# A change to a kernel

A Trainium2 kernel in Tile for eight cores. Each change is traced through the code before it is run; then its result is given, and at the end why.

## The inputs

From the reference program:

~~~python
kernel_name = 'mk_adj_preln_d2_adj_512_130db9'
_drawn_inputs = setup_float32
def setup_float32(seed: int = 0):
    np.random.seed(seed)
    _w = jnp.asarray
    def _rec_inputs():
        import jax
        import jax.numpy as jnp
        _gk = jax.random.key(0)
        x = 7.22e-05 + 1 * jax.random.normal(jax.random.fold_in(_gk, 1), (64, 256, 512), jnp.float32)
        _a = jax.random.bernoulli(jax.random.fold_in(_gk, 2), 0.125, (64, 256, 256))
        _a = jnp.logical_or(_a, jnp.swapaxes(_a, -1, -2))
        _a = jnp.logical_or(_a, jnp.eye(256, dtype=bool))
        _af = _a.astype(jnp.float32)
        _af = _af * jax.random.uniform(jax.random.fold_in(_gk, 3), (64, 256, 256), jnp.float32, 0.05, 1)
        adj = _af
        return x, adj
    x, adj = _rec_inputs()
    def _L0_gnn_setup():
        import jax, jax.numpy as jnp
        import numpy as np
        B, N, D = (8, 2048, 512)
        key = jax.random.key(0)
        ks = jax.random.split(key, 8)
        scale = 0.5 / np.sqrt(D)
        x = jax.random.normal(ks[0], (B, N, D), dtype=jnp.float32)
        adj = jax.random.uniform(ks[1], (B, N, N), dtype=jnp.float32)
        Wq_w = jax.random.normal(ks[2], (D, D), dtype=jnp.float32) * scale
        Wk_w = jax.random.normal(ks[3], (D, D), dtype=jnp.float32) * scale
        Wv_w = jax.random.normal(ks[4], (D, D), dtype=jnp.float32) * scale
        Wq_b = jnp.zeros((D,), dtype=jnp.float32)
        Wk_b = jnp.zeros((D,), dtype=jnp.float32)
        Wv_b = jnp.zeros((D,), dtype=jnp.float32)
        return {'x': x, 'adj': adj, 'Wq_w': Wq_w, 'Wq_b': Wq_b, 'Wk_w': Wk_w, 'Wk_b': Wk_b, 'Wv_w': Wv_w, 'Wv_b': Wv_b}
    _L0_gnn_all = _L0_gnn_setup()
    _L0_gnn_in = {k: v for k, v in _L0_gnn_all.items() if k in ('Wq_w', 'Wq_b', 'Wk_w', 'Wk_b', 'Wv_w', 'Wv_b', )}
    del _L0_gnn_all
    def _L1_gnn_setup():
        import jax, jax.numpy as jnp
        import numpy as np
        EPS = 1e-06
        key = jax.random.key(0)
        k1, k2, k3 = jax.random.split(key, 3)
        B, N, F, O = (8, 4096, 512, 512)
        x = jax.random.normal(k1, (B, N, F), dtype=jnp.float32)
        adj = jax.random.uniform(k2, (B, N, N), dtype=jnp.float32)
        W = jax.random.normal(k3, (O, 2 * F), dtype=jnp.float32) * (1.0 / np.sqrt(2 * F))
        return {'x': x, 'adj': adj, 'W': W}
    _L1_gnn_all = _L1_gnn_setup()
    _L1_gnn_in = {k: v for k, v in _L1_gnn_all.items() if k in ('W', )}
    del _L1_gnn_all
    return {
        "x": x,
        "adj": adj,
        "L0_gnn_Wq_w": _L0_gnn_in["Wq_w"],
        "L0_gnn_Wq_b": _L0_gnn_in["Wq_b"],
        "L0_gnn_Wk_w": _L0_gnn_in["Wk_w"],
        "L0_gnn_Wk_b": _L0_gnn_in["Wk_b"],
        "L0_gnn_Wv_w": _L0_gnn_in["Wv_w"],
        "L0_gnn_Wv_b": _L0_gnn_in["Wv_b"],
        "L1_gnn_W": _L1_gnn_in["W"],
    }
def setup_float32(seed=0):
    import zlib
    import numpy as np
    out = dict(_drawn_inputs(seed))
    spreads = {'L0_gnn_Wq_b': (0.0, 0.1), 'L0_gnn_Wk_b': (0.0, 0.1), 'L0_gnn_Wv_b': (0.0, 0.1)}
    factors = {}
    for name, (base, spread) in spreads.items():
        noise = np.random.default_rng([zlib.crc32(name.encode()), seed]).standard_normal(out[name].shape)
        drawn = base * np.exp(spread * noise) if base else spread * noise
        out[name] = jnp.asarray(drawn.astype(out[name].dtype))
    for name, factor in factors.items():
        out[name] = (out[name] * factor).astype(out[name].dtype)
    return out
def setup_inputs():
    return {k: jnp.asarray(v).astype(jnp.bfloat16) for k, v in setup_float32(0).items()}
~~~

## The kernel

This version passes the check below.

~~~python
import math
from concourse import mybir
from concourse.bass import MemoryType
from concourse.libnrt import (
    PhysicalAddress,
    get_dma_mask_from_physical,
    logical_to_physical_core_id,
)
from concourse.masks import make_identity
BF = mybir.dt.bfloat16
F32 = mybir.dt.float32
ACT = mybir.ActivationFunctionType
ALU = mybir.AluOpType
AX = mybir.AxisListType
NG = 8
LN_SCALE = 2.0**-40
P = 128
def input_shard_spec():
    s = ("core_a", "core_b", "hbm")
    return {"x": (s, None, None), "adj": (s, None, None)}
def kernel(tc, ins, outs):
    nc = tc.nc
    x, adj = ins["x"], ins["adj"]
    out = outs[0]
    groups = [list(range(8))]
    with (
        tc.tile_pool(name="const", bufs=1) as cpool,
        tc.tile_pool(name="inp", bufs=1) as ipool,
        tc.tile_pool(name="work", bufs=2) as wpool,
        tc.tile_pool(name="small", bufs=3) as spool,
        tc.tile_pool(name="mm", bufs=6, space=MemoryType.PSUM) as mpool,
        tc.tile_pool(name="tp", bufs=2, space=MemoryType.PSUM) as tpool,
    ):
        xs = [ipool.tile([P, 2, 512], BF, name=f"x{g}") for g in range(NG)]
        x0h = [xs[0][:, t] for t in range(2)]
        wk = [cpool.tile([P, 1, 512], BF, name=f"wk{i}") for i in range(2)]
        wk.append(wpool.tile([P, 2, 512], BF, tag="hT1", bufs=6, name="wk2"))
        wq = [cpool.tile([P, 1, 512], BF, name=f"wq{i}") for i in range(2)]
        wq.append(wpool.tile([P, 2, 512], BF, tag="hT1", bufs=6, name="wq2"))
        wvT = cpool.tile([P, 4, 512], BF, name="wvT")
        wT = cpool.tile([P, 8, 512], BF, name="wT")
        aTs = cpool.tile([P, 2, NG * 256], BF, name="aTs")
        bq = cpool.tile([P, 4], BF, name="bq")
        bv = cpool.tile([P, 512], BF, name="bv")
        def load_x(eng, g):
            eng.dma_start(out=xs[g][:], in_=x[g].rearrange("(t p) d -> p t d", p=P))
        wqd = ins["L0_gnn_Wq_w"][:, :].rearrange("(c p) d -> p c d", p=P)
        wkd = ins["L0_gnn_Wk_w"][:, :].rearrange("(c p) d -> p c d", p=P)
        E = mybir.EngineType
        with tc.manual_schedule(engines={E.SP, E.Activation}):
            x0d = x[0].rearrange("(t p) d -> p t d", p=P)
            for o in range(4):
                i, u = min(o, 2), o // 3
                nc.scalar.dma_start(out=wk[i][:, u], in_=wkd[:, o])
                nc.sync.dma_start(out=wq[i][:, u], in_=wqd[:, o])
                if o == 0:
                    nc.sync.dma_start(out=x0h[0], in_=x0d[:, 0])
                    nc.scalar.dma_start(out=x0h[1], in_=x0d[:, 1])
            nc.scalar.preload_act_table_set("natural_log_exp_and_others")
            for hf in range(2):
                nc.sync.dma_start_transpose(out=wvT[:, 2 * hf : 2 * hf + 2], in_=ins["L0_gnn_Wv_w"][:, hf * 256 : hf * 256 + 256])
            load_x(nc.sync, 1)
            nc.sync.dma_start(out=bv[:], in_=ins["L0_gnn_Wv_b"][:].rearrange("(o d) -> o d", o=1).to_broadcast([P, 512]))
            nc.sync.dma_start(out=bq[:], in_=ins["L0_gnn_Wq_b"][:].rearrange("(c p) -> p c", p=P),
                                allow_slow_non_contiguous=True)
            load_x(nc.sync, 2)
            nc.sync.dma_start_transpose(out=aTs[:], in_=adj[:].rearrange("g i j -> (g i) j"))
            for g in range(3, NG):
                load_x(nc.sync, g)
        ident = cpool.tile([P, P], BF, name="ident")
        make_identity(nc, ident[:])
        ones = cpool.tile([P, 1], BF, name="ones")
        nc.vector.memset(ones[:], 1.0)
        lnb = cpool.tile([P, 1], F32, name="lnb")
        nc.vector.memset(lnb[:], 1e-5 * LN_SCALE)
        expb = cpool.tile([P, 1], F32, name="expb")
        nc.vector.memset(expb[:], -20.0 * math.log(2.0))
        rounds = [(g, t) for g in range(NG - 2) for t in range(2)]
        recv = [ipool.tile([P, NG - 1, 512], BF, name=f"recv{g}_{t}") for g, t in rounds]
        pieces = [(g, t, ch) for g in range(NG - 2, NG) for t in range(2) for ch in range(2)]
        part = {p: ipool.tile([P, NG, 256], BF, name="part{}_{}_{}".format(*p)) for p in pieces}
        shared = [r[:] for r in recv] + [part[p][:, 1:] for p in pieces]
        osb = xs
        adn = {4: wq[0][:, 0, :], 5: wq[1][:, 0, :], 6: wk[0][:, 0, :], 7: wk[1][:, 0, :]}
        adn = {g: a.rearrange("p (t j) -> p t j", t=2) for g, a in adn.items()}
        def load_adn(g):
            nc.sync.dma_start(out=adn[g], in_=adj[g].rearrange("(t p) j -> p t j", p=P))
        def degrees(g):
            s = st[g]
            for n in ("deg", "rdeg"):
                s[n] = spool.tile([P, 2], F32, tag=n, name=n)
            if g in adn:
                nc.vector.tensor_reduce(out=s["deg"][:], in_=adn[g], op=ALU.add, axis=AX.X)
                nc.vector.tensor_scalar(s["deg"][:], s["deg"][:], 1e-6, None, ALU.max)
            else:
                nc.vector.tensor_scalar(s["deg"][:], s["dps"][:, 2:4], 1e-6, None, ALU.max)
            nc.vector.reciprocal(s["rdeg"][:], s["deg"][:])
        M = cpool.tile([P, 4, 512], BF, name="M")
        cvec = cpool.tile([P, 4], F32, name="cvec")
        st = [{} for _ in range(NG)]
        def aT(g, k, t):
            o = g * 256 + t * P
            return aTs[:, k, o : o + P]
        def rstd_of(mv, tag):
            rstd = spool.tile([P, 2], F32, tag=f"rs{tag}", bufs=2)
            nc.scalar.activation(rstd[:], mv[:, :, 1], ACT.Ln, bias=lnb[:], scale=LN_SCALE)
            nc.scalar.activation(rstd[:], rstd[:], ACT.Exp, bias=expb[:], scale=-0.5)
            return rstd
        def neg_mean(mv, rstd, tag):
            nmr = spool.tile([P, 2], F32, tag=f"nm{tag}", bufs=2)
            nc.vector.scalar_tensor_tensor(nmr[:], mv[:, :, 0], -1.0, rstd[:], ALU.mult, ALU.mult)
            return nmr
        def ln1_bn(g, t):
            s = st[g]
            if t == 0:
                s["sb1"] = spool.tile([P, 2, 6], F32, tag="st1", bufs=2, name="sb1")
                s["mv"] = spool.tile([P, 2, 2], F32, tag="mv1", bufs=2, name="mv1")
            nc.vector.bn_stats(s["sb1"][:, t, :], xs[g][:, t, :])
        def ln1_ag(g):
            for t in range(2):
                nc.vector.bn_aggr(st[g]["mv"][:, t, :], st[g]["sb1"][:, t, :])
        def ln1_rstd(g):
            st[g]["rstd"] = rstd_of(st[g]["mv"], "1")
        def ln1_b(g):
            s = st[g]
            s["nmr"] = neg_mean(s["mv"], s["rstd"], "1")
        def ln1_relu(g, t):
            s = st[g]
            if t == 0:
                s["h"] = wpool.tile([P, 2, 512], BF, tag="h1", name="h1")
            c = slice(t, t + 1)
            nc.scalar.activation(s["h"][:, t, :], xs[g][:, t, :], ACT.Relu, bias=s["nmr"][:, c], scale=s["rstd"][:, c])
        def relu1_dve(g, t):
            s = st[g]
            if "h" not in s:
                s["h"] = wpool.tile([P, 2, 512], BF, tag="h1", name="h1")
            c = slice(t, t + 1)
            h = s["h"][:, t, :]
            nc.vector.tensor_scalar(h, xs[g][:, t, :], s["rstd"][:, c], s["nmr"][:, c], ALU.mult, ALU.add)
            nc.vector.tensor_scalar(h, h, 0.0, None, ALU.max)
        def ln1_c(g):
            ln1_relu(g, 0)
            ln1_relu(g, 1)
        def transpose_h(h, tag, bufs):
            hT = wpool.tile([P, 2, 4, P], BF, tag=f"hT{tag}", bufs=bufs, name=f"hT{tag}")
            ps = tpool.tile([P, 2, 4, P], BF, tag="tp", name="tps")
            for t in range(2):
                for c in range(4):
                    nc.tensor.transpose(ps[:, t, c, :], h[:, t, c * P : (c + 1) * P], ident[:])
            nc.vector.tensor_copy(hT[:], ps[:])
            return hT
        def t1(g):
            st[g]["hT"] = transpose_h(st[g]["h"], "1", 6)
        def t1_halves(g):
            hT = st[g]["hT"] = wpool.tile([P, 2, 4, P], BF, tag="hT1", bufs=6, name="hT1")
            for t in range(2):
                ps = tpool.tile([P, 4, P], BF, tag="tp", name="tps")
                for c in range(4):
                    nc.tensor.transpose(ps[:, c, :], st[g]["h"][:, t, c * P : (c + 1) * P], ident[:])
                nc.vector.tensor_copy(hT[:, t], ps[:])
        def t1_dma(g):
            hT = st[g]["hT"] = wpool.tile([P, 2, 4, P], BF, tag="hT1", bufs=6, name="hT1")
            nc.sync.dma_start_transpose(out=hT[:].rearrange("p t c n -> p (t c) n"), in_=st[g]["h"][:].rearrange("p t d -> p (t d)"))
        def gproj_pe(g, hf):
            hT = st[g]["hT"]
            if hf == 0:
                st[g]["GT"] = wpool.tile([P, 4, 256], BF, tag="GT", name="GT")
            ps = st[g]["pg", hf] = mpool.tile([P, 2, 256], F32, tag="mm", name="pg")
            for e in range(2):
                d2 = hf * 2 + e
                for c in range(4):
                    nc.tensor.matmul(ps[:, e, :], M[:, c, d2 * P : (d2 + 1) * P], hT[:, :, c, :], start=(c == 0), stop=(c == 3))
        def gproj_ev(g, hf):
            for e in range(2):
                gproj_ev1(g, hf * 2 + e)
        def gproj_ev1(g, d2):
            nc.scalar.activation(st[g]["GT"][:, d2, :], st[g]["pg", d2 // 2][:, d2 % 2, :], ACT.Identity, bias=cvec[:, d2 : d2 + 1])
        def gproj(g):
            for hf in range(2):
                gproj_pe(g, hf)
                gproj_ev(g, hf)
        def vproj_pe(g, t):
            hT = st[g]["hT"]
            if t == 0:
                st[g]["V"] = wpool.tile([P, 2, 512], BF, tag="V", name="V")
            ps = st[g]["pv", t] = mpool.tile([P, 512], F32, tag="mm", name="pv")
            for c in range(4):
                nc.tensor.matmul(ps[:], hT[:, t, c, :], wvT[:, c, :], start=(c == 0), stop=(c == 3))
        def vproj_ev(g, t):
            nc.vector.tensor_tensor(st[g]["V"][:, t, :], st[g]["pv", t][:], bv[:], ALU.add)
        def vproj(g):
            for t in range(2):
                vproj_pe(g, t)
                vproj_ev(g, t)
        def scores_pe(g):
            hT, GT = st[g]["hT"], st[g]["GT"]
            ps = st[g]["ps"] = mpool.tile([P, 2, 256], F32, tag="mm", name="ps")
            for t in range(2):
                for c in range(4):
                    nc.tensor.matmul(ps[:, t, :], hT[:, t, c, :], GT[:, c, :], start=(c == 0), stop=(c == 3))
        def scores_ev(g):
            scores_exp(g)
            scores_mul(g)
        def scores_exp(g):
            E_ = st[g]["E"] = wpool.tile([P, 2, 256], BF, tag="E", name="E")
            PT = st[g]["PT"] = wpool.tile([P, 2, 256], BF, tag="PT", name="PT")
            nc.scalar.activation(E_[:], st[g]["ps"][:], ACT.Exp)
        def scores_mul(g):
            E_, PT = st[g]["E"], st[g]["PT"]
            nc.vector.tensor_tensor(PT[:], E_[:], aTs[:, :, g * 256 : (g + 1) * 256], ALU.mult)
        def scores(g):
            scores_pe(g)
            scores_ev(g)
        def attend_pe(g):
            s = st[g]
            PT, V = s["PT"], s["V"]
            dps = s["dps"] = tpool.tile([P, 4], F32, tag="tp", name="dps")
            for n in ("rden", "rs2", "rsd", "nm2"):
                s[n] = spool.tile([P, 2], F32, tag=n, name=n)
            s["sb2"] = spool.tile([P, 2, 6], F32, tag="st2", name="sb2")
            s["mv2"] = spool.tile([P, 2, 2], F32, tag="mv2", name="mv2")
            s["h2"] = wpool.tile([P, 2, 512], BF, tag="h2", name="h2")
            if g not in adn:
                for t in range(2):
                    for k in range(2):
                        nc.tensor.matmul(dps[:, 2 + t : 3 + t], aT(g, k, t), ones[:], start=(k == 0), stop=(k == 1))
            for t in range(2):
                for k in range(2):
                    nc.tensor.matmul(dps[:, t : t + 1], PT[:, k, t * P : (t + 1) * P], ones[:], start=(k == 0), stop=(k == 1))
            s["pa"] = []
            for t in range(2):
                ps = mpool.tile([P, 512], F32, tag="mm", name="pa")
                s["pa"].append(ps)
                for k in range(2):
                    nc.tensor.matmul(ps[:], PT[:, k, t * P : (t + 1) * P], V[:, k, :], start=(k == 0), stop=(k == 1))
        def attend_den(g):
            s = st[g]
            nc.vector.reciprocal(s["rden"][:], s["dps"][:, 0:2])
            if g not in adn:
                degrees(g)
        def x1_of(g, t):
            s = st[g]
            nc.vector.scalar_tensor_tensor(xs[g][:, t, :], s["pa"][t][:], s["rden"][:, t : t + 1], xs[g][:, t, :], ALU.mult, ALU.add)
        def stats2(g, t):
            s = st[g]
            nc.vector.bn_stats(s["sb2"][:, t, :], xs[g][:, t, :])
            nc.vector.bn_aggr(s["mv2"][:, t, :], s["sb2"][:, t, :])
        def rstd2(g, t):
            rs = st[g]["rs2"][:, t : t + 1]
            nc.scalar.activation(rs, st[g]["mv2"][:, t, 1:2], ACT.Ln, bias=lnb[:], scale=LN_SCALE)
            nc.scalar.activation(rs, rs, ACT.Exp, bias=expb[:], scale=-0.5)
        def scales2(g, t):
            s = st[g]
            c = slice(t, t + 1)
            nc.vector.tensor_tensor(s["rsd"][:, c], s["rs2"][:, c], s["deg"][:, c], ALU.mult)
            nc.vector.scalar_tensor_tensor(s["nm2"][:, c], s["mv2"][:, t, 0:1], -1.0, s["rsd"][:, c], ALU.mult, ALU.mult)
        def relu2(g, t, cols=slice(0, 512)):
            s = st[g]
            c = slice(t, t + 1)
            nc.scalar.activation(s["h2"][:, t, cols], xs[g][:, t, cols], ACT.Relu, bias=s["nm2"][:, c], scale=s["rsd"][:, c])
        def relu2_dve(g, t, cols):
            s = st[g]
            c = slice(t, t + 1)
            h = s["h2"][:, t, cols]
            nc.vector.tensor_scalar(h, xs[g][:, t, cols], s["rsd"][:, c], s["nm2"][:, c], ALU.mult, ALU.add)
            nc.vector.tensor_scalar(h, h, 0.0, None, ALU.max)
        def t2_half(g, t):
            s = st[g]
            if t == 0:
                s["h2T"] = wpool.tile([P, 2, 4, P], BF, tag="hT2", name="hT2")
            ps = tpool.tile([P, 4, P], BF, tag="tp", name="tps")
            for c in range(4):
                nc.tensor.transpose(ps[:, c, :], s["h2"][:, t, c * P : (c + 1) * P], ident[:])
            nc.vector.tensor_copy(s["h2T"][:, t], ps[:])
        def t2(g):
            st[g]["h2T"] = transpose_h(st[g]["h2"], "2", 2)
        def ln2_early(g, late=lambda: None, between=lambda: None):
            x1_of(g, 0)
            stats2(g, 0)
            rstd2(g, 0)
            x1_of(g, 1)
            stats2(g, 1)
            rstd2(g, 1)
            scales2(g, 0)
            relu2(g, 0)
            late()
            between()
            scales2(g, 1)
            relu2_dve(g, 1, slice(0, 512))
            t2_dma(g)
        def ln2_late(g):
            x1_of(g, 0)
            stats2(g, 0)
            rstd2(g, 0)
            x1_of(g, 1)
            stats2(g, 1)
            out_relu(g - 1, 0)
            rstd2(g, 1)
            scales2(g, 0)
            relu2(g, 0)
            out_add(g - 1, 0)
            out_relu(g - 1, 1)
            scales2(g, 1)
            relu2(g, 1)
            out_add(g - 1, 1)
        def t2_dma(g):
            hT = st[g]["h2T"] = wpool.tile([P, 2, 4, P], BF, tag="hT2", name="hT2")
            nc.sync.dma_start_transpose(out=hT[:].rearrange("p t c n -> p (t c) n"), in_=st[g]["h2"][:].rearrange("p t d -> p (t d)"))
        def uproj_half(g, t):
            s = st[g]
            if t == 0:
                s["U"] = wpool.tile([P, 2, 512], BF, tag="U", name="U")
            ps = mpool.tile([P, 512], F32, tag="mm", name="pu")
            for c in range(4):
                nc.tensor.matmul(ps[:], s["h2T"][:, t, c, :], wT[:, 4 + c, :], start=(c == 0), stop=(c == 3))
            nc.scalar.activation(s["U"][:, t, :], ps[:], ACT.Copy, scale=s["rdeg"][:, t : t + 1])
        def outp1(g, ts=(0, 1)):
            hT = st[g]["h2T"]
            for t in ts:
                ps = st[g]["po", t] = mpool.tile([P, 512], F32, tag="mm", name="po")
                for c in range(4):
                    nc.tensor.matmul(ps[:], hT[:, t, c, :], wT[:, c, :], start=(c == 0), stop=False)
        def outp2_mm(g, ts=(0, 1)):
            s = st[g]
            for t in ts:
                ps = s["po", t]
                for k in range(2):
                    nc.tensor.matmul(ps[:], aT(g, k, t), s["U"][:, k, :], start=False, stop=(k == 1))
        def out_relu(g, t):
            s = st[g]
            r = s["r", t] = wpool.tile([P, 512], BF, tag="r", name="r")
            nc.scalar.activation(r[:], s["po", t][:], ACT.Relu, scale=s["rdeg"][:, t : t + 1])
        def out_add(g, t):
            nc.vector.tensor_tensor(osb[g][:, t, :], st[g]["r", t][:], xs[g][:, t, :], ALU.add)
        warm = wpool.tile([P, 512], BF, tag="E", name="warm")
        nc.vector.memset(warm[:], 0.0)
        def warm_up(n):
            ps = tpool.tile([P, 512], F32, tag="tp")
            for _ in range(n):
                nc.tensor.matmul(ps[:], warm[:, 0:P], warm[:], start=True, stop=True)
        def agg_weights(g):
            aTd = st[g]["aTd"] = wpool.tile([P, 2, 256], BF, tag="E", name="aTd")
            for k in range(2):
                nc.vector.tensor_scalar(aTd[:, k, :], aTs[:, k, g * 256 : (g + 1) * 256], st[g]["rdeg"][:, k : k + 1], None, ALU.mult)
        def agg(g):
            s = st[g]
            aggT = s["aggT"] = wpool.tile([P, 4, 256], BF, tag="U", name="aggT")
            for hf in range(2):
                ps = mpool.tile([P, 2, 256], F32, tag="mm", name="pagg")
                for e in range(2):
                    c = 2 * hf + e
                    for k in range(2):
                        nc.tensor.matmul(ps[:, e, :], s["h2"][:, k, c * P : (c + 1) * P], s["aTd"][:, k, :], start=(k == 0), stop=(k == 1))
                if not hf:
                    nc.vector.tensor_copy(aggT[:, 2 * hf : 2 * hf + 2, :], ps[:])
                else:
                    nc.scalar.copy(aggT[:, 2 * hf : 2 * hf + 2, :], ps[:])
        def piece_a(g, t, ch):
            s = st[g]
            ps = s["pp", t, ch] = mpool.tile([P, 256], F32, tag="mm", name="pp")
            for c in range(4):
                nc.tensor.matmul(ps[:], s["h2T"][:, t, c, :], wT[:, c, ch * 256 : (ch + 1) * 256], start=(c == 0), stop=False)
        def piece_b(g, t, ch):
            s = st[g]
            for c in range(4):
                nc.tensor.matmul(s["pp", t, ch][:], s["aggT"][:, c, t * P : (t + 1) * P], wT[:, 4 + c, ch * 256 : (ch + 1) * 256],
                                 start=False, stop=(c == 3))
        def piece_relu(g, t, ch):
            s = st[g]
            r = s["r", t, ch] = wpool.tile([P, 256], BF, tag="r", name="rp")
            nc.scalar.activation(r[:], s["pp", t, ch][:], ACT.Relu, scale=s["rdeg"][:, t : t + 1])
        def piece_add(g, t, ch):
            nc.vector.tensor_tensor(part[g, t, ch][:, 0, :], st[g]["r", t, ch][:], xs[g][:, t, ch * 256 : (ch + 1) * 256], ALU.add)
        pms = []
        def weights_m(os, c1s=range(4)):
            if not pms:
                pms.extend(mpool.tile([P, 512], F32, tag="mm", name="pm") for _ in range(4))
            pss = pms
            for o in os:
                for c1 in c1s:
                    nc.tensor.matmul(pss[c1][:], wq[min(o, 2)][:, o // 3, c1 * P : (c1 + 1) * P], wk[min(o, 2)][:, o // 3, :], start=(o == 0), stop=(o == 3))
        def weights_m_evict(c1s):
            for c1 in c1s:
                nc.scalar.copy(M[:, c1, :], pms[c1][:])
        def weights_c():
            ps = tpool.tile([P, 4], F32, tag="tp")
            for c in range(4):
                for o in range(4):
                    nc.tensor.matmul(ps[:, c : c + 1], wk[min(o, 2)][:, o // 3, c * P : (c + 1) * P], bq[:, o : o + 1], start=(o == 0), stop=(o == 3))
            nc.vector.tensor_copy(cvec[:], ps[:])
        def iteration(g, first=None, second=None, before=None):
            scores(g)
            if first is not None:
                ln1_bn(first, 1)
                ln1_ag(first)
            uproj_half(g - 1, 0)
            if before is not None:
                if g == 2:
                    ln1_relu(before, 0)
                else:
                    ln1_relu(before, 1)
                    t1_dma(before)
            if first is not None:
                ln1_rstd(first)
            uproj_half(g - 1, 1)
            if before is not None and g == 2:
                relu1_dve(before, 1)
                t1_dma(before)
            if first is not None:
                ln1_b(first)
                ln1_relu(first, 0)
                if g > 2:
                    ln1_relu(first, 1)
                    t1_dma(first)
            if g == 4:
                degrees(g)
            attend_pe(g)
            attend_den(g)
            outp1(g - 1)
            outp2_mm(g - 1)
            if g < 4:
                ln2_early(g, late=(lambda: (ln1_relu(first, 1), t1_dma(first))) if g == 2 else (lambda: None))
            else:
                ln2_late(g)
            if g == NG - 2:
                agg_weights(g)
            if second is not None:
                ln1_bn(second, 0)
                ln1_bn(second, 1)
                ln1_ag(second)
            gproj(g + 1)
            if g >= 4:
                degrees(g + 1)
            if g < 4:
                out_relu(g - 1, 0)
                out_relu(g - 1, 1)
            if second is not None:
                ln1_rstd(second)
            vproj_pe(g + 1, 0)
            vproj_ev(g + 1, 0)
            if g < 4:
                out_add(g - 1, 0)
            vproj_pe(g + 1, 1)
            vproj_ev(g + 1, 1)
            if second is not None:
                ln1_b(second)
                ln1_relu(second, 0)
            if g >= 4:
                t2(g)
            else:
                out_add(g - 1, 1)
            if g == 2:
                ln1_bn(7, 0)
        with tc.manual_schedule(engines={E.PE, E.DVE, E.Activation}):
            with tc.manual_schedule(engines={E.SP}):
                warm_up(5)
                ln1_bn(0, 0)
                ln1_bn(0, 1)
                ln1_ag(0)
                ln1_rstd(0)
                ln1_b(0)
                h0 = st[0]["h"] = wpool.tile([P, 2, 512], BF, tag="h1", name="h1")
                nm, rs = st[0]["nmr"], st[0]["rstd"]
                nc.scalar.activation(h0[:, 0, :], xs[0][:, 0, :], ACT.Relu, bias=nm[:, 0:1], scale=rs[:, 0:1])
                relu1_dve(0, 1)
                weights_m([0, 1, 2])
                weights_m([3], [0])
                t1_halves(0)
                weights_m([3], [1, 2, 3])
                ln1_bn(1, 0)
                ln1_bn(1, 1)
                ln1_ag(1)
                weights_m_evict([0, 1, 2, 3])
                ln1_rstd(1)
                vproj_pe(0, 0)
                vproj_pe(0, 1)
                weights_c()
                ln1_b(1)
                ln1_relu(1, 0)
                relu1_dve(1, 1)
                ln1_bn(2, 0)
                gproj(0)
                ln1_bn(2, 1)
                ln1_ag(2)
                ln1_rstd(2)
                t1(1)
                vproj_ev(0, 0)
                ln1_b(2)
                vproj_ev(0, 1)
                scores_pe(0)
                scores_ev(0)
                ln1_c(2)
                t1_dma(2)
                nc.sync.dma_start_transpose(out=wT[:], in_=ins["L1_gnn_W"][:, :])
                vproj(1)
                attend_pe(0)
                attend_den(0)
                x1_of(0, 0)
                stats2(0, 0)
                gproj_pe(1, 0)
                gproj_ev(1, 0)
                x1_of(0, 1)
                rstd2(0, 0)
                stats2(0, 1)
                gproj_pe(1, 1)
                gproj_ev(1, 1)
                vproj_pe(2, 0)
                scores_pe(1)
                vproj_pe(2, 1)
                rstd2(0, 1)
                scales2(0, 0)
                vproj_ev(2, 0)
                scales2(0, 1)
                scores_exp(1)
                relu2(0, 0)
                relu2_dve(0, 1, slice(0, 512))
                t2_dma(0)
                scores_mul(1)
                vproj_ev(2, 1)
                attend_pe(1)
                attend_den(1)
                gproj_pe(2, 0)
                gproj_pe(2, 1)
                x1_of(1, 0)
                stats2(1, 0)
                rstd2(1, 0)
                gproj_ev1(2, 0)
                gproj_ev1(2, 1)
                x1_of(1, 1)
                stats2(1, 1)
                gproj_ev1(2, 2)
                rstd2(1, 1)
                scales2(1, 0)
                relu2(1, 0)
                ln1_bn(3, 0)
                scales2(1, 1)
                relu2_dve(1, 1, slice(0, 512))
                t2_dma(1)
                gproj_ev1(2, 3)
                ln1_bn(3, 1)
                ln1_ag(3)
                uproj_half(0, 0)
                uproj_half(0, 1)
                ln1_rstd(3)
                ln1_b(3)
                ln1_relu(3, 0)
                relu1_dve(3, 1)
                t1_dma(3)
                for g in adn:
                    load_adn(g)
            ln1_bn(4, 0)
            ln1_bn(4, 1)
            ln1_ag(4)
            outp1(0)
            outp2_mm(0)
            out_relu(0, 0)
            out_add(0, 0)
            out_relu(0, 1)
            out_add(0, 1)
            ln1_rstd(4)
            ln1_b(4)
            ln1_bn(5, 0)
            iteration(2, 5, 6, before=4)
            iteration(3, 7, before=6)
            mark = recv[0][:, 0, 0:2]
            for src in (wvT[:, 0, 0:2], wT[:, 0, 0:2], aTs[:, 0, 0:2], st[0]["U"][:, 0, 0:2]):
                nc.gpsimd.tensor_copy(mark, src)
            with tc.collective(replica_groups=groups, shared_outs=shared, sems=len(rounds) + len(pieces)) as cc:
                for g in range(4, NG - 1):
                    iteration(g)
                b, c = NG - 2, NG - 1
                scores(c)
                agg(b)
                b0, b1, b2, b3 = pieces[:4]
                c0, c1, c2, c3 = pieces[4:]
                attend_pe(c)
                attend_den(c)
                piece_a(*b0)
                piece_b(*b0)
                piece_a(*b1)
                piece_b(*b1)
                x1_of(c, 0)
                stats2(c, 0)
                piece_relu(*b0)
                rstd2(c, 0)
                x1_of(c, 1)
                piece_add(*b0)
                scales2(c, 0)
                stats2(c, 1)
                piece_relu(*b1)
                relu2(c, 0)
                rstd2(c, 1)
                piece_add(*b1)
                agg_weights(c)
                piece_a(*b2)
                piece_b(*b2)
                piece_relu(*b2)
                piece_a(*b3)
                t2_half(c, 0)
                scales2(c, 1)
                relu2_dve(c, 1, slice(256, 512))
                relu2(c, 1, slice(0, 256))
                piece_add(*b2)
                piece_b(*b3)
                piece_a(*c0)
                piece_relu(*b3)
                t2_half(c, 1)
                piece_add(*b3)
                agg(c)
                piece_a(*c1)
                for p in (c0, c1):
                    piece_b(*p)
                    piece_relu(*p)
                    piece_add(*p)
                for p in (c2, c3):
                    piece_a(*p)
                    piece_b(*p)
                    piece_relu(*p)
                    piece_add(*p)
                for arm in tc.SwitchCoreId([mybir.EngineType.Pool, mybir.EngineType.SP], n=256):
                    rank = arm.logical % 8
                    if rank == 0:
                        total = 0
                        for r in range(1, 8):
                            peer = logical_to_physical_core_id(arm.logical + r, arm.node_id_4, trn_type="TRN2")
                            total += bin(get_dma_mask_from_physical(peer, arm.pa.phys)).count("1")
                        cc.wait_entry_barrier(synchronizes=shared)
                        og = out[:].rearrange("(r g) (t p) d -> g t p r d", g=NG, p=P)
                        for i, (g, t) in enumerate(rounds):
                            nc.sync.dma_start(out=og[g, t][:, 0], in_=osb[g][:, t, :])
                            cc.wait_inc(cc.sems[i], total, acquire=[recv[i][:]])
                            nc.sync.dma_start(out=og[g, t][:, 1:], in_=recv[i][:])
                        for i, p in enumerate(pieces):
                            g, t, ch = p
                            cc.wait_inc(cc.sems[len(rounds) + i], total, acquire=[part[p][:, 1:]])
                            nc.sync.dma_start(out=og[g, t][:, :, ch * 256 : (ch + 1) * 256], in_=part[p][:])
                    else:
                        dst = logical_to_physical_core_id(arm.logical - rank, arm.node_id_4, trn_type="TRN2")
                        pa = PhysicalAddress.from_phys(dst, node_id=arm.node_id_4)
                        mask = get_dma_mask_from_physical(arm.pa.phys, dst)
                        sends = [(recv[i][:, rank - 1], osb[g][:, t], i) for i, (g, t) in enumerate(rounds)]
                        sends += [(part[p][:, rank], part[p][:, 0], len(rounds) + i) for i, p in enumerate(pieces)]
                        for to, frm, i in sends:
                            cc.remote_dma(to, frm, remote_sem=cc.sems[i], pid=pa.pnc, routing_id=pa.rid, dma_engine_mask=mask)
~~~

## The check

Each version is built for the chip and then run in the instruction-level simulator with its race detector on. The run must end, and the outputs must be finite and agree with the reference within bounds. A version can fail by a data race, a semaphore race, a deadlock, NaN or inf, wrong values, a read of memory that it has not written, or a refusal by the build. The simulator fills memory that was never written with NaN and refuses most reads of bytes that still belong to an earlier tile. Tile gives a tile its slot at its first write; tiles of one tag take their slots in the order in which the code first writes them, while other ready work may be reordered; a deadlock over slots is found when the kernel is built. The race detector takes semaphore waits and drains, with what follows from them, as order. Queue order serves between TensorE's matmuls and transposes, except in the row-tile case below; on another engine it does not order a compute instruction's write after an earlier compute instruction's read, whatever the distance. It also counts as data races, when nothing orders them, two engines on one PSUM bank and 32-partition quadrant, reads included; two matmuls from different row tiles of one tiling mode into one bank and quadrant; and two Pool instructions in which different Q7 cores both read or both write the same 16 partitions, the cores being counted from each operand's start partition. A wait on an engine's compute instruction covers its earlier compute instructions. Most reads of SBUF or PSUM bytes last written under another tensor's name are refused, padding included.

## Change 1, to the kernel above

~~~diff
--- before.py
+++ after.py
@@ -233,9 +233,10 @@
                 s["pa"].append(ps)
                 for k in range(2):
                     nc.tensor.matmul(ps[:], PT[:, k, t * P : (t + 1) * P], V[:, k, :], start=(k == 0), stop=(k == 1))
+        def attend_rden(g):
+            nc.vector.reciprocal(st[g]["rden"][:], st[g]["dps"][:, 0:2])
         def attend_den(g):
-            s = st[g]
-            nc.vector.reciprocal(s["rden"][:], s["dps"][:, 0:2])
+            attend_rden(g)
             if g not in adn:
                 degrees(g)
         def x1_of(g, t):
@@ -274,20 +275,6 @@
             nc.vector.tensor_copy(s["h2T"][:, t], ps[:])
         def t2(g):
             st[g]["h2T"] = transpose_h(st[g]["h2"], "2", 2)
-        def ln2_early(g, late=lambda: None, between=lambda: None):
-            x1_of(g, 0)
-            stats2(g, 0)
-            rstd2(g, 0)
-            x1_of(g, 1)
-            stats2(g, 1)
-            rstd2(g, 1)
-            scales2(g, 0)
-            relu2(g, 0)
-            late()
-            between()
-            scales2(g, 1)
-            relu2_dve(g, 1, slice(0, 512))
-            t2_dma(g)
         def ln2_late(g):
             x1_of(g, 0)
             stats2(g, 0)
@@ -388,69 +375,72 @@
                 for o in range(4):
                     nc.tensor.matmul(ps[:, c : c + 1], wk[min(o, 2)][:, o // 3, c * P : (c + 1) * P], bq[:, o : o + 1], start=(o == 0), stop=(o == 3))
             nc.vector.tensor_copy(cvec[:], ps[:])
-        def iteration(g, first=None, second=None, before=None):
+        def iteration_early(g, before, first, second=None):
             scores(g)
-            if first is not None:
-                ln1_bn(first, 1)
-                ln1_ag(first)
             uproj_half(g - 1, 0)
-            if before is not None:
-                if g == 2:
-                    ln1_relu(before, 0)
-                else:
-                    ln1_relu(before, 1)
-                    t1_dma(before)
-            if first is not None:
-                ln1_rstd(first)
+            relu1_dve(before, 1)
+            ln1_relu(before, 0)
+            t1_dma(before)
             uproj_half(g - 1, 1)
-            if before is not None and g == 2:
-                relu1_dve(before, 1)
-                t1_dma(before)
-            if first is not None:
-                ln1_b(first)
-                ln1_relu(first, 0)
-                if g > 2:
-                    ln1_relu(first, 1)
-                    t1_dma(first)
+            ln1_bn(first, 1)
+            ln1_ag(first)
+            ln1_rstd(first)
+            attend_pe(g)
+            attend_rden(g)
+            outp1(g - 1)
+            outp2_mm(g - 1)
+            x1_of(g, 0)
+            stats2(g, 0)
+            rstd2(g, 0)
+            degrees(g)
+            x1_of(g, 1)
+            stats2(g, 1)
+            rstd2(g, 1)
+            scales2(g, 0)
+            relu2(g, 0)
+            ln1_b(first)
+            scales2(g, 1)
+            relu2_dve(g, 1, slice(0, 512))
+            t2_dma(g)
+            relu1_dve(first, 1)
+            ln1_relu(first, 0)
+            t1_dma(first)
+            if second is not None:
+                ln1_bn(second, 0)
+                ln1_bn(second, 1)
+                ln1_ag(second)
+            gproj(g + 1)
+            out_relu(g - 1, 0)
+            out_relu(g - 1, 1)
+            if second is not None:
+                ln1_rstd(second)
+            vproj_pe(g + 1, 0)
+            vproj_ev(g + 1, 0)
+            out_add(g - 1, 0)
+            vproj_pe(g + 1, 1)
+            vproj_ev(g + 1, 1)
+            if second is not None:
+                ln1_b(second)
+            out_add(g - 1, 1)
+            if second is not None:
+                ln1_bn(7, 0)
+        def iteration(g):
+            scores(g)
+            uproj_half(g - 1, 0)
+            uproj_half(g - 1, 1)
             if g == 4:
                 degrees(g)
             attend_pe(g)
             attend_den(g)
             outp1(g - 1)
             outp2_mm(g - 1)
-            if g < 4:
-                ln2_early(g, late=(lambda: (ln1_relu(first, 1), t1_dma(first))) if g == 2 else (lambda: None))
-            else:
-                ln2_late(g)
+            ln2_late(g)
             if g == NG - 2:
                 agg_weights(g)
-            if second is not None:
-                ln1_bn(second, 0)
-                ln1_bn(second, 1)
-                ln1_ag(second)
             gproj(g + 1)
-            if g >= 4:
-                degrees(g + 1)
-            if g < 4:
-                out_relu(g - 1, 0)
-                out_relu(g - 1, 1)
-            if second is not None:
-                ln1_rstd(second)
-            vproj_pe(g + 1, 0)
-            vproj_ev(g + 1, 0)
-            if g < 4:
-                out_add(g - 1, 0)
-            vproj_pe(g + 1, 1)
-            vproj_ev(g + 1, 1)
-            if second is not None:
-                ln1_b(second)
-                ln1_relu(second, 0)
-            if g >= 4:
-                t2(g)
-            else:
-                out_add(g - 1, 1)
-            if g == 2:
-                ln1_bn(7, 0)
+            degrees(g + 1)
+            vproj(g + 1)
+            t2(g)
         with tc.manual_schedule(engines={E.PE, E.DVE, E.Activation}):
             with tc.manual_schedule(engines={E.SP}):
                 warm_up(5)
@@ -560,8 +550,8 @@
             ln1_rstd(4)
             ln1_b(4)
             ln1_bn(5, 0)
-            iteration(2, 5, 6, before=4)
-            iteration(3, 7, before=6)
+            iteration_early(2, 4, 5, 6)
+            iteration_early(3, 6, 7)
             mark = recv[0][:, 0, 0:2]
             for src in (wvT[:, 0, 0:2], wT[:, 0, 0:2], aTs[:, 0, 0:2], st[0]["U"][:, 0, 0:2]):
                 nc.gpsimd.tensor_copy(mark, src)
~~~

### Trace

1. Hunks in order.
 - `attend_rden(g)` is split out of `attend_den`: the reciprocal of `dps[:, 0:2]` into `rden`.
 - `ln2_early` is deleted and its body moves into the new function.
 - `iteration` is split in two. `iteration_early(g, before, first, second=None)` serves groups 2 and 3; `iteration(g)` serves groups 4 to 6. Tags touched include `h1`, `rs1`, `nm1`, `st1`, `mv1`, `hT1`, `deg`, `rdeg`, `mm`, `r`, `E`, `U`. The layer-1 relus for `before` and `first` change in order and in engine.
 - The two calls become `iteration_early(2, 4, 5, 6)` and `iteration_early(3, 6, 7)`.

2. `attend_rden` and `degrees`. For g = 2 and 3, `g not in adn`, so `degrees(g)` reads `s["dps"][:, 2:4]`. The matmuls on `aT(g, k, t)` in `attend_pe(g)` write those columns. `degrees` now comes after `rstd2(g, 0)` on DVE. Does a further `tp` tile recycle `dps` before that read? `outp1` and `outp2_mm` use tag `mm`, and `t1_dma` and `t2_dma` use no PSUM, so none comes between. `deg` is first read by `scales2(g, 0)` and `rdeg` by `uproj_half(g, ...)` in the next iteration. Both follow `degrees(g)`, so this place is sound.

3. `ln2_early` is gone. Does any caller remain? Its only caller was the old `iteration`. The new body inlines `x1_of`, `stats2`, `rstd2`, `scales2`, `relu2`, `relu2_dve` and `t2_dma` in a consistent order: `scales2(g, 1)` precedes `relu2_dve(g, 1, ...)`, and both halves of `h2` are written before `t2_dma(g)`. `h2` is made once, in `attend_pe`. No fault here.

4. `iteration(g)` for g = 4, 5, 6. In the old code these calls had `first`, `second` and `before` all None. What remained was scores, two `uproj_half`, `degrees` if g is 4, attend, outp, `ln2_late`, `agg_weights` at 6, gproj, `degrees(g + 1)`, the vproj pairs and `t2`. `vproj(g + 1)` expands to pe 0, ev 0, pe 1, ev 1, which is the old order. The instruction stream is identical.

5. PSUM slots of tag `mm` in `iteration_early(2, ...)`, six buffers. First writes run ps, pu0, pu1, pa0, pa1, po0, po1, pg0, pg1, pv0, pv1. po1 takes the slot of ps, freed by `scores_exp`. pg0 and pg1 take those of pu0 and pu1, freed by the `ACT.Copy` activations. pv0 and pv1 take those of pa0 and pa1, freed by the two `x1_of`. Each releaser is written earlier on its engine, so there is no cycle.

6. Small tags with two buffers. In iteration 2, `rs1` holds group 4, then 5, then 6. Group 6's `ln1_rstd` takes group 4's slot after both relus of 4. Group 7's, in iteration 3, takes group 5's slot after the relus of 5. `nm1` follows the same sequence. `st1` and `mv1`: `ln1_bn(6, 0)` recycles group 4, whose `ln1_b(4)` ran before the call. `ln1_bn(7, 0)` recycles the `sb1` of 5, consumed by `ln1_ag(5)`, and `ln1_ag(7)` recycles the `mv` of 5 after `ln1_b(5)`. All of these releases come earlier in program order.

7. Relus of `before` in iteration 2, with group 4:
 `relu1_dve(before, 1)`, `ln1_relu(before, 0)`, `t1_dma(before)`.
 In the old code half 0 always came first. Does either helper depend on that order? `relu1_dve` has `if "h" not in s: s["h"] = wpool.tile(..., tag="h1", ...)`. `st[4]` has no `h` yet, so tile A is made and DVE writes `A[:, 1, :]`.
 `ln1_relu(4, 0)` then has `if t == 0: s["h"] = wpool.tile([P, 2, 512], BF, tag="h1", name="h1")`, with no test for an existing entry. It makes a second tile B, rebinds `st[4]["h"]` to it, and ACT writes only `B[:, 0, :]`.

8. Next is `t1_dma(4)`: `in_=st[g]["h"][:].rearrange("p t d -> p (t d)")`. That reads all 1024 columns of B. Columns 512 to 1023, which are half 1, have no write under B; the wanted values sit in A. Is there any later or earlier write to `B[:, 1, :]`? No call of `relu1_dve(4, 1)` or `ln1_relu(4, 1)` follows the rebinding, so nothing writes that half.

9. What lies in those bytes? The `h1` tag has two slots. First writes run h of 0, 1, 2, 3, then A, then B. A takes the slot of group 2 (freed by `t1_dma(2)`) and B that of group 3 (freed by `t1_dma(3)`). Half 1 of B's slot therefore still holds group 3's relu output, last written under the earlier tile. The check refuses such a read. On the values alone, group 4 would get half of group 3's hidden rows, which are finite.

10. Can a deadlock over `h1` appear first at build? A has only its DVE accessors, so it is released once they finish. B waits on `t1_dma(3)`, which is in the earlier SP block. In iteration 2 for `first` = 5, the A-like tile takes A's slot and the B-like tile takes B's slot after `t1_dma(4)`. Nothing waits forward, so the slots do not deadlock and the program goes on to the simulator.

11. Repeats: `relu1_dve(first, 1)` followed by `ln1_relu(first, 0)` does the same for groups 5 and 7, and iteration 3 with `before` = 6 does it for group 6. The prologue is clear of it: group 0 gets its tile explicitly, and groups 1 and 3 call `ln1_relu(g, 0)` before `relu1_dve(g, 1)`.

12. Weighing. Operands, PSUM slots and the small tags hold. The lost half tile is certain on every schedule, because the rebinding happens when the Python code is traced. It is met first at `t1_dma(4)`, long before any output is stored, so a wrong value would only be the downstream form of it. The forecast is a refused read of bytes belonging to an earlier `h1` tile.

Verdict before the run: it reads memory that it has not written, or goes out of bounds (chance of passing: 2 in 100).

### Result

The version read memory that it had not written, or went out of bounds.

~~~text
concourse.bass_interp.WorkerFailure: Worker process crashed during simulation: 1 (exit code 1), 2 (exit code 1), 3 (exit code 1), 4 (exit code 1), 5 (exit code 1), 6 (exit code 1), 7 (exit code 1), 8 (exit code 1)
Worker 1 raised RuntimeError: Attempt to read data for sbuf tensor h1_633 (id: 119) accessed memory that's potentially conflicting with
- h1_565 (line 130, id: 105)
(The other workers' errors are in this exception's `raised`, and on stderr.)
~~~

## Trying a fix

Steps 7 to 9 found this fault. `h1_633` is likely their tile B, and `h1_565`, made at line 130, the tile of group 3. `ln1_relu` must reuse an existing `h`; a guard there mends groups 4 to 7 and keeps the new relu order.

~~~diff
--- before.py
+++ after.py
@@ -127,5 +127,5 @@
         def ln1_relu(g, t):
             s = st[g]
-            if t == 0:
+            if "h" not in s:
                 s["h"] = wpool.tile([P, 2, 512], BF, tag="h1", name="h1")
             c = slice(t, t + 1)
~~~

Both relus of a group now write one tile, whichever runs first, so `t1_dma` reads two written halves. Groups 1 to 3 still get their tile at their first relu. With one tile per group, groups 4 to 7 take the `h1` slots of 2, 3, 4 and 5, each freed by an earlier `t1_dma`. The remaining risk is a slot cycle from the new tile count, or a race in the reordered code that the crash hid; the recounted tags show no cycle. Chance of passing: 91 in 100.

The patched version passed the check.

The pass confirms that one `h1` tile per group, made by whichever relu comes first, gives `t1_dma` both written halves, and that no slot cycle showed, and no race behind the crash; the patched version was not run on a chip. The patch cures the fault. It gives up no part of the change.

## Why change 1 failed

The deciding rule comes from the check: most reads of bytes last written under an earlier tile are refused under a new tile's name, and the read in `t1_dma(4)` is one of them. Before the change, the half-0 call came first for every group that used both helpers, so `if t == 0:` never met an existing tile. A chip would be harmed too (not run): by the code, group 4's half 1 would be old finite rows and the computed half would be dropped.

The trace in hindsight. The forecast before the run was right, and by the real cause. Steps 7 and 8 decided it: the rebinding in `ln1_relu` and the full read in `t1_dma(4)`; step 9 named the earlier tile. The result settles step 10's doubt, since the build gave a program that reached the simulator. Step 11's repeats for groups 5, 6 and 7 follow from the same lines, but no run shows them separately; the patched version passes with all of them mended by the one guard. The verdict rested on no left-out lines.

To carry over. When a change reorders helpers that each create a shared tile on first use, check every helper's creation test: one guarded by the half index rather than by the tile's existence replaces the tile that the other helper has already written.
